# A change to a kernel

A Trainium2 kernel in raw Bass. Each change is traced through the code before it is run; then its result is given, and at the end why.

## The inputs

From the reference program:

~~~python
kernel_name = 'mk_decoder_postln_d2_seqx_r8_0d206c'
~~~

The reference program's inputs, by name, type and shape:

~~~text
x: float32 [2, 512, 128]
ctx_768: float32 [2, 32, 96]
mask_BxS2_bk0: bool [2, 32]
mask_BxS_bf1: bool [2, 512]
mask_BxS2_bf1: bool [2, 32]
L0_attn_W_in: float32 [512, 128]
L0_attn_conv_w: float32 [256, 1, 4]
L0_attn_conv_b: float32 [256]
L0_attn_W_gates: float32 [512, 256]
L0_attn_b_gates: float32 [512]
L0_attn_forget_base: float32 [256]
L0_attn_W_out: float32 [128, 256]
L0_attn_gamma1: float32 [128]
L0_attn_gamma2: float32 [128]
L0_attn_W_grow: float32 [512, 128]
L0_attn_W_shrink: float32 [128, 256]
L0_xattn_W_q: float32 [128, 512]
L0_xattn_W_k: float32 [96, 512]
L0_xattn_W_v: float32 [96, 512]
L0_xattn_W_o: float32 [512, 128]
L0_xattn_b_o: float32 [128]
L0_ffn_w_ln1: float32 [128]
L0_ffn_w_ln2: float32 [128]
L0_ffn_W_kvd: float32 [128, 32]
L0_ffn_W_qd: float32 [128, 32]
L0_ffn_W_ku: float32 [32, 64]
L0_ffn_W_qu: float32 [32, 64]
L0_ffn_W_vu: float32 [32, 128]
L0_ffn_W_ropeq: float32 [32, 64]
L0_ffn_W_ropek: float32 [128, 64]
L0_ffn_W_o: float32 [128, 128]
L0_ffn_Wg_s: float32 [128, 128]
L0_ffn_Wu_s: float32 [128, 128]
L0_ffn_Wd_s: float32 [128, 128]
L0_ffn_Wg_r: float32 [7, 128, 128]
L0_ffn_Wu_r: float32 [7, 128, 128]
L0_ffn_Wd_r: float32 [7, 128, 128]
L0_ffn_W_router: float32 [128, 7]
L0_ffn_routing_bias: float32 [7]
L1_attn_A: float32 [128, 16]
L1_attn_Wd: float32 [128, 128]
L1_attn_bd: float32 [128]
L1_attn_Wb: float32 [16, 128]
L1_attn_bb: float32 [16]
L1_attn_Wc: float32 [16, 128]
L1_attn_bc: float32 [16]
L1_xattn_Wq: float32 [128, 128]
L1_xattn_Wk: float32 [96, 128]
L1_xattn_Wv: float32 [96, 128]
L1_xattn_W_film_in: float32 [128, 256]
L1_xattn_b_film_in: float32 [256]
L1_xattn_W_film_out: float32 [128, 256]
L1_xattn_b_film_out: float32 [256]
L1_xattn_g_norm_in: float32 [128]
L1_xattn_b_norm_in: float32 [128]
L1_xattn_g_norm_out: float32 [128]
L1_xattn_b_norm_out: float32 [128]
L1_xattn_g_ffn: float32 [128]
L1_xattn_b_ffn: float32 [128]
L1_xattn_W1: float32 [128, 512]
L1_xattn_b1: float32 [512]
L1_xattn_W2: float32 [512, 128]
L1_xattn_b2: float32 [128]
L1_xattn_log_dt: float32 [128]
L1_xattn_A_re: float32 [128, 64]
L1_xattn_A_im: float32 [128, 64]
L1_xattn_C_re: float32 [128, 64]
L1_xattn_C_im: float32 [128, 64]
L1_xattn_D_skip: float32 [128]
L1_xattn_mod_gate: float32 []
L1_ffn_gate_w: float32 [8, 128]
L1_ffn_wg: float32 [8, 128, 176]
L1_ffn_wu: float32 [8, 128, 176]
L1_ffn_wd: float32 [8, 176, 128]
L1_ffn_swg: float32 [128, 352]
L1_ffn_swu: float32 [128, 352]
L1_ffn_swd: float32 [352, 128]
~~~

## The kernel

This version passes the check below. Parts that the changes do not touch are left out, as marked.

~~~python
import math
from contextlib import ExitStack
import concourse.bass as bass
import numpy as np
from concourse import mybir
F32 = mybir.dt.float32
BF16 = mybir.dt.bfloat16
U8 = mybir.dt.uint8
U32 = mybir.dt.uint32
ALU = mybir.AluOpType
ACT = mybir.ActivationFunctionType
X = mybir.AxisListType.X
B, T, D = 2, 512, 128
NT = T // 128
J = 32
CD = 96
H0, H1 = 8, 4
NH, HD = 16, 8
E0, E1 = 7, 8
U0 = E0 + 1
SH0 = 1
I1 = 176
SH1 = -(-2 * I1 // 128)
RB1 = E1 * I1 // 128
UB1 = SH1 + RB1
NS = 16
PA, PB_ = 16, 32
NF = 512
NFB = NF // 128
BIG = 2.0 ** 100
TWO_PI = 6.283184
ROUND = 1.5 * 2.0 ** 23
PRODUCTS = 6
ZROWS = 21
MROWS = PRODUCTS * HD + ZROWS
KROWS = MROWS + 3
def _ln(t):
    return [f"{t}.sq", f"{t}.l", f"{t}.r"]
_U = list(range(U0))
_N = list(range(NS))
_K = list(range(UB1))
PAIRS = range(NH // 2)
GROUPS, UNITS = NH // 4, 10
STAGE_ENDS = {3: 0, 7: 1, 9: 2}
PV_LAG, YC_LAG, YT_LAG = 2, 12, 14
def attention_events(n):
    out = []
    g, r = divmod(n - PV_LAG, UNITS)
    if g >= 0 and r in STAGE_ENDS:
        out.append(("pv", g, STAGE_ENDS[r]))
    g, r = divmod(n - YT_LAG, UNITS)
    if 0 <= g < GROUPS and r == 0:
        out.append(("yT", g, 0))
    return out
def unit_steps(k, units, shared, p):
    out = []
    if k < units:
        out += [f"{p}g{k}", f"{p}u{k}"]
        if k == shared:
            out += [f"{p}wt"]
        if k >= shared:
            out += [f"{p}w{k}"]
    return out + ([f"{p}d{k}"] if k else [])
LAG = YT_LAG - UNITS + 1
_ATT_PE = [x for n in range(GROUPS * UNITS + LAG)
           for x in ([f"su{n}"] if n < GROUPS * UNITS else [])
           + [f"pv{g}.{i}" if kind == "pv" else f"yT{g}" for kind, g, i in attention_events(n)]]
_ATT_ACT = [x for n in range(GROUPS * UNITS + LAG)
            for x in ([f"su{n}"] if n < GROUPS * UNITS else []) + ([f"yc{(n - YC_LAG) // UNITS}"]
                                                                   if n >= YC_LAG and (n - YC_LAG) % UNITS == 0 else [])]
SPLIT = ["kk", "qq", "kr", "qr", "kl", "ql"]
STEPS = {
    "pe": [
        "h1.ss", "z0", "z1", "z2", "z3", "g0", "g1", "g2", "g3", "rg", "h4.ss", "gr0", "gr1", "gr2", "gr3", "shr",
        "ln1.c", "ln1.v", "xa.s0", "xa.s1", "xa.t0", "xa.t1", "xa.o", "ln2.c", "ln2.v",
        "m1.ss", "lat", "kf", "q0", "q1", "v",
# ... lines 77 to 85 left out
    "act": [
        "h1.sq", "h1.l", "h1.r", "cv0", "cv1", "gg0", "gg1", "tf0", "tf1", "ti0", "ti1",
        "al0", "al1", "sa0", "sa1", "lb0", "lb1", "hb0", "hb1", "h4.sq", "h4.l", "h4.r", "gm0", "gm1", *_ln("ln1"),
        "xa.e0", "xa.e1", "xa.a0", "xa.a1", *_ln("ln2"), "m1.sq", "m1.l", "m1.n", "m1.m", "m1.r", "lat",
        "kh", "qh", "km", "qm", "v", "nmt", *_ATT_ACT, "yt",
        "f1.sq", "f1.l", "f1.n", "f1.m", "f1.r", *[x for u in _U for x in [f"sl{u}"] + ["wt"] * (u == SH0)], *_ln("ln3"),
        "bc", "ab", "ex", "sp", *[f"{n}{i}" for i in _N for n in ("aa", "bb")], *_ln("ln4"),
        *_ln("lni"), "xb.e", "lni.g", "xb.a", "s0", "s1", "s2", "s3", "xit", *_ln("lnf"), "lnf.g",
        "u0", "u1", "u2", "u3", *_ln("lno"), "lno.g", *_ln("ln5"), *[x for k in _K for x in [f"el{k}"] + ["wt1"] * (k == SH1)],
# ... lines 95 to 111 left out
_HALF = (0, 1)
STEPS_W = {
    "pe": ["kv", "m0", "v0", "k1", "m1", "f0", "f1", "kp", "kt", "kf0", "kf1",
           *[f"xf{c}{i}" for c in _HALF for i in _HALF]],
    "act": ["fb.a", "fb.e", "fb.l", "dt", "th", "sh", "sy", "kv0", "kv", "s1", "s2", "eP",
            "eQ", "sQ", "kp", "kl", "rt", "kf0", "kf1", "rt1"],
    "dve": ["km", "kb0", "kb1", "tm", *[f"z{i}" for i in range(1, 10)], *[f"a{i}" for i in range(1, 7)],
            "r1", "q1", "r2", "q2", "rQ0", "qQ0", "m0a", "m0b", "rQ1", "qQ1", "v0", "k1", "vr",
            "m1", "VF0", "VF1", "P",
# ... lines 121 to 127 left out
def steps_of(engine, lane):
    if lane == "w":
        return STEPS_W[engine]
    left_out = SPLIT if (engine, lane) in (("dve", 1), ("pool", 0)) else ()
    return [n for n in STEPS[engine] if n not in left_out]
def layouts():
    groups = {
# ... lines 135 to 140 left out
        "win": [("Win", 512)],
        "xa0": [("Wk", 512), ("Wv", 512), ("WqT", 512), ("Wo", 512), ("ctx", B * J)],
        "sq": [("Cm", 128), ("ones", 128), ("id", 128)],
        "mla": [("lat", 64), ("kx", 128), ("kr", 128), ("ks", 128), ("q", 128), ("qs", 128), ("v", 128), ("o", 128),
# ... lines 145 to 148 left out
        "s4d": [("Are", 128), ("Aim", 128), ("Cre", 128), ("Cim", 128), ("ldt", 128), ("lb", PB_), ("la", PA)],
        "dft": [("F", NT * 2 * NF), ("G", 2 * NF // 128 * T)],
        "ffn1": [("g", 128 * UB1), ("u", 128 * UB1), ("d", 128 * UB1)],
        "bf": [("id", 128), ("mS", 128), ("mT", 128), ("one", 128)],
        "sel0": [("s", 128 * E0)],
        "selA": [("s", 128 * 2 * NS)],
        "sel1": [("s", 128 * RB1)],
    }
    out = {}
    for g, items in groups.items():
        at, d = 0, {}
        for name, n in items:
            d[name] = (at, n)
            at += n
        out[g] = (d, at)
    return out
BF_GROUPS = ("bf", "sel0", "selA", "sel1")
def build(nc, dram, out):
    lay = layouts()
    with ExitStack() as ctx:
        def sb(name, shape, dt=F32):
            return ctx.enter_context(nc.sbuf_tensor(name, shape, dt))
        lanes = (0, 1, "w")
        sems = {(e, l): ctx.enter_context(nc.semaphore(f"{e}_steps_{l}")) for e in STEPS for l in lanes}
        order = {(e, l): steps_of(e, l) for e in STEPS for l in lanes}
        place = {k: {n: i + 1 for i, n in enumerate(v)} for k, v in order.items()}
        for k, v in order.items():
            assert len(place[k]) == len(v), k
        said = {k: 0 for k in order}
        def done(engine, lane, name):
            k = (engine, lane)
            assert place[k][name] == said[k] + 1, (k, name, "expected", order[k][said[k]])
            said[k] += 1
            return sems[k], 1
        def after(engine, lane, name):
            return sems[engine, lane], place[engine, lane][name]
        def splitter(b):
            return ("dve", "pool")[b]
        loads = {n: ctx.enter_context(nc.semaphore(f"load_{n}")) for n in
                 ["x0", "x1", "vec", "win", "hawk", "xa0", "sq", "mla", "moe0", "late", "s4d", "dft", "ffn1", "bf", "sel0",
                  "selA", "sel1", "km", "kr", "tm"]}
        stack = {(w, b): ctx.enter_context(nc.semaphore(f"stack_{w}{b}")) for w in "kqm" for b in range(B)}
        kshuf = ctx.enter_context(nc.semaphore("kernel_rows_moved"))
        stored = ctx.enter_context(nc.semaphore("stored"))
        PS = ctx.enter_context(nc.psum_tensor("PS", [128, 8, T], F32))
        RA = sb("RA", [128, lay["win"][1] + lay["hawk"][1] + lay["xa0"][1]])
        RR = sb("RR", [128, 16384])
        AR = [sb(f"AR{b}", [128, 16, T]) for b in range(B)]
        def flat(b, i, j):
            return AR[b][:, i:j, :].rearrange("p a t -> p (a t)")
        tiles = {}
        for g, (d, n) in lay.items():
            if g == "hawk":
                tiles[g] = RA[:, 0:n]
            elif g == "xa0":
                tiles[g] = RA[:, lay["hawk"][1]:lay["hawk"][1] + n]
            elif g == "win":
                at = lay["hawk"][1] + lay["xa0"][1]
                tiles[g] = RA[:, at:at + n]
            elif g == "moe0":
                tiles[g] = RA[:, 0:n]
            elif g == "sel0":
                at = lay["moe0"][1] + 1
                tiles[g] = RA[:, at:at + n // 2]
            elif g == "dft":
                tiles[g] = RR[:, 0:n]
            elif g == "ffn1":
                tiles[g] = RR[:, 8192:8192 + n]
            elif g == "selA":
                tiles[g] = RR[:, 13600:13600 + n // 2]
            elif g == "sel1":
                tiles[g] = RR[:, 15648:15648 + n // 2]
            elif g == "s4d":
                tiles[g] = flat(1, 14, 16)[:, 0:n]
            else:
                tiles[g] = sb(f"W_{g}", [128, n // (2 if g in BF_GROUPS else 1)])[:, :]
        def w(group, name, a=0, n=None):
            c, full = lay[group][0][name]
            t = tiles[group].bitcast(BF16) if group in BF_GROUPS else tiles[group]
            return t[:, c + a:c + a + (full if n is None else n)]
        def vec(name, i=0):
            return w("vec", name, i, 1)
        Xin = [sb(f"x_in{b}", [128, T]) for b in range(B)]
        kmask_w, krow_w, tmask_w = (sb("kmask", [128, B * H0 * J // 4], U32), sb("krow", [1, B * (H0 + H1) * J // 4], U32),
                                    sb("tmask", [128, B * NT // 4], U32))
# ... lines 234 to 242 left out
        VF = sb("VF", [128, B, 512])
# ... lines 244 to 246 left out
        stats = sb("stats", [128, B * 1024])
        parts48 = sb("parts", [128, B, NT, 48], BF16)
        spb = [parts48[:, b] for b in range(B)]
        wT = [sb(f"wT{b}", [48, T], BF16) for b in range(B)]
        Vaug = [sb(f"Vaug{b}", [128, NT, NH, HD + 1]) for b in range(B)]
        KL = sb("KL", [128, NT, 128])
        Kf = sb("Kf", [128, 2, NFB, 128])
        QT = RR[:, 0:4096].rearrange("p (d l) -> p d l", l=PB_)
        PT = RR[:, 4096:6144].rearrange("p (d l) -> p d l", l=PA)
        Ksb = RR[:, 6144:7168]
        Kdl = RR[:, 7168:7680]
        KV = [[RR[:, (2 * b + i) * 4096:(2 * b + i + 1) * 4096].bitcast(BF16).rearrange("p (h t) -> p h t", h=NH)
               for b in range(B)] for i in range(2)]
        Kst, Qst = KV
        P = [AR[s_][:, 11 + i, :] for s_ in range(2) for i in range(5)]
        XT = flat(0, 11, 13).rearrange("p (j b d) -> p j b d", j=NT, b=B)
        Yf = flat(1, 11, 15).rearrange("p (c f n) -> p c f n", c=2, f=NFB)
        Zt = flat(0, 13, 15).rearrange("p (c n) -> p c n", c=2)
        def A(b, i):
            return AR[b][:, i, :]
        def S(b, c, n):
            return stats[:, 1024 * b + c:1024 * b + c + n]
        def routing(c, n):
            return stats[:, c:c + n]
        def dct(i):
            return flat(1, 11, 14)[:, 128 * i:128 * i + 128]
        def tb(name):
            at, l = {"tQ": (6144, PB_), "rQ": (10240, PB_), "p1": (12288, PA), "p2": (14336, PA)}[name]
            n = 64 if name == "rQ" else 128
            return RR[:, at:at + n * l].rearrange("p (d l) -> p d l", l=l)
        def bank(i):
            return PS[:, i, :]
        def own(b, i):
            return PS[:, 4 * b + i, :]
        def grid(ap, k):
            return ap.rearrange("p (a k) -> p a k", k=k)
        def over(ap, shape, at):
            return ap.unsqueeze(at).to_broadcast(shape)
        half = [[flat(b, 8, 11)[:, 256 * i:256 * i + 256].bitcast(BF16) for i in range(6)] for b in range(B)]
        KP = [half[b][0:3] for b in range(B)]
        QP = [half[b][3:6] for b in range(B)]
        def split(engine, tt, b):
            engine.wait_ge(*after("dve", b, "q2"))
            tt(A(b, 5), A(b, 5), A(b, 6), ALU.add, (b, "kk"))
            tt(A(b, 4), A(b, 4), A(b, 1), ALU.add, (b, "qq"))
            engine.wait_ge(*after("act", b, "kh"))
            tt(A(b, 6), A(b, 5), KP[b][0], ALU.subtract, (b, "kr"))
            engine.wait_ge(*after("act", b, "qh"))
            tt(A(b, 1), A(b, 4), QP[b][0], ALU.subtract, (b, "qr"))
            engine.wait_ge(*after("act", b, "km"))
            tt(KP[b][2], A(b, 6), KP[b][1], ALU.subtract, (b, "kl"))
            engine.wait_ge(*after("act", b, "qm"))
            tt(QP[b][2], A(b, 1), QP[b][1], ALU.subtract, (b, "ql"))
        M1_BANKS = (3, 6, 7, 1)
        block = ctx.enter_context(nc.Block())
        @block.sync
        def _(sp):
            def load(name, dst, src=None):
                sp.dma_start(dst, dram[name] if src is None else src).then_inc(loads[name], 16)
            load("x0", Xin[0][:, :], dram["x"][:, 0:T])
            load("sq", tiles["sq"])
            load("vec", tiles["vec"])
            load("win", tiles["win"])
            load("x1", Xin[1][:, :], dram["x"][:, T:2 * T])
            load("s4d", tiles["s4d"])
            load("km", kmask_w[:, :])
            load("kr", krow_w[:, :])
            load("tm", tmask_w[:, :])
            load("xa0", tiles["xa0"])
            load("hawk", tiles["hawk"])
            load("late", tiles["late"])
            load("bf", tiles["bf"])
            load("mla", tiles["mla"])
            def parts(b, part):
                for which, dst, src, rows in (("k", Kst[b], KP[b], "hmhlhm"), ("q", Qst[b], QP[b], "hhmhlm")):
                    sp.wait_ge(*(after(splitter(b), b, f"{which}l") if part == "l"
                                 else after("act", b, f"{which}{part}")))
                    for c in range(PRODUCTS):
                        if rows[c] == part:
                            sp.dma_start(dst[c * HD:(c + 1) * HD, :, :], src["hml".index(part)])\
                                .then_inc(stack[which, b], 16)
            sp.wait_ge(*after("act", "w", "kp"))
            for a in range(PA):
                sp.dma_start(Kdl[:, PB_ * a:PB_ * a + PB_],
                             Ksb[a:128:32, :].rearrange("p (d l) -> p d l", l=PB_)).then_inc(kshuf, 16)
            for b in range(B):
                sp.wait_ge(*after("pe", "w", "kt"))
                if b == 0:
                    for q in range(B):
                        sp.dma_start(RR[PRODUCTS * HD:KROWS, 8192 * q:8192 * q + 4096], dram["ones"])\
                            .then_inc(stack["k", q], 16)
                        sp.dma_start(RR[PRODUCTS * HD:MROWS, 8192 * q + 4096:8192 * q + 8192],
                                     dram["ones"][0:ZROWS, :]).then_inc(stack["q", q], 16)
                for part in "hml":
                    parts(b, part)
            for b in range(B):
                sp.wait_ge(*after("pe", b, "xa.o"))
            load("moe0", tiles["moe0"])
            load("sel0", tiles["sel0"])
            for b in range(B):
                sp.wait_ge(*after("act", b, "nmt"))
                sp.dma_start(Qst[b][MROWS:KROWS, :, :], wT[b][:, :]).then_inc(stack["m", b], 16)
            for b in range(B):
                sp.wait_ge(*after("pe", b, f"su{GROUPS * UNITS - 1}"))
            load("selA", tiles["selA"])
            load("dft", tiles["dft"])
            load("ffn1", tiles["ffn1"])
            load("sel1", tiles["sel1"])
            for b in range(B):
                sp.wait_ge(*after("dve", b, "X6"))
                sp.dma_start(out[:, b * T:(b + 1) * T], Xin[b][:, :]).then_inc(stored, 16)
            sp.wait_ge(stored, 16 * B)
        @block.tensor
        def _(pe):
            mm, tr = nc.tensor.matmul, nc.tensor.transpose
            def layernorm(t, ready, i=0):
                for b in range(B):
                    pe.wait_ge(*after("dve", b, ready))
                    mm(own(b, i), w("sq", "Cm"), A(b, 0), start=True, stop=True).then_inc(*done("pe", b, f"{t}.c"))
                mean_squares(t, i + 1)
            def mean_squares(t, i):
                for b in range(B):
                    pe.wait_ge(*after("act", b, f"{t}.sq"))
                    mm(own(b, i), w("sq", "ones"), A(b, 1), start=True, stop=True).then_inc(*done("pe", b, f"{t}.v"))
            def squares(b, t, i):
                pe.wait_ge(*after("act", b, f"{t}.sq"))
                mm(own(b, i), w("sq", "ones"), A(b, 1), start=True, stop=True).then_inc(*done("pe", b, f"{t}.ss"))
            def kernel_products():
                pe.wait_ge(*after("dve", "w", "P"))
                pe.wait_ge(*after("pool", "w", "Q"))
                for i in range(32):
                    for q in range(4):
                        d = 32 * q + i
                        last = mm(bank(2 + i // 16)[32 * q:32 * q + PA, PB_ * (i % 16):PB_ * (i % 16) + PB_],
                                  PT[:, d, :], QT[:, d, :], start=True, stop=True)
                last.then_inc(*done("pe", "w", "kp"))
            ctxT = w("xa0", "ctx")
            pe.wait_ge(loads["sq"], 16)
            for b in range(B):
# ... lines 386 to 458 left out
            for b in range(B):
                for k in range(2):
                    pe.wait_ge(*after("dve", b, f"hm{k}"))
                    last = mm(own(b, 0), w("hawk", "Wsh", 128 * k, 128), A(b, 3 + k), start=(k == 0), stop=(k == 1))
                last.then_inc(*done("pe", b, "shr"))
# ... lines 464 to 497 left out
            for b in range(B):
                squares(b, "m1", 0)
            pe.wait_ge(*after("act", "w", "kl"))
            for b in range(B):
                pe.wait_ge(*after("dve", b, "xm"))
# ... lines 503 to 516 left out
                last.then_inc(*done("pe", b, "v"))
            def blocks(ap, which):
                step = which[-1] - which[0]
                return grid(ap, 128)[:, which[0]:which[-1] + 1:step or 1, :]
            def max_unit(b, pair, u):
                hs = (2 * pair, 2 * pair + 1)
                n = 5 * pair + "ABCDE".index(u)
                ring = bank(n % 3)
                if n >= 3:
                    pe.wait_ge(*after("dve", b, f"mx{(n - 3) // 5}.{'ABCDE'[(n - 3) % 5]}"))
                elif b:
                    pe.wait_ge(*after("dve", 0, f"mx{NH // 2 - 1}.E"))
                    if n == 0:
                        pe.wait_ge(*after("act", 0, "nmt"))
                segs = {"A": [(hs[0], 3, 0)], "B": [(hs[0], 2, 0), (hs[0], 0, 384)],
                        "C": [(hs[1], 3, 0)], "D": [(hs[1], 2, 0), (hs[1], 0, 384)],
                        "E": [(hs[0], 1, 0), (hs[1], 1, 256)]}[u]
                for h, qt, c in segs:
                    n_ = 128 * (qt + 1)
                    mm(ring[:, c:c + n_], Qst[b][0:MROWS, h, 128 * qt:128 * qt + 128], Kst[b][0:MROWS, h, 0:n_],
                       start=(qt, c) == segs[0][1:], stop=False)
                masked = {"A": [3], "B": [2, 3], "C": [3], "D": [2, 3], "E": [1, 3]}[u]
                last = mm(blocks(ring, masked), w("bf", "id"), over(w("bf", "mS"), [128, len(masked), 128], 1),
                          start=False, stop=True)
                last.then_inc(*done("pe", b, f"mx{pair}.{u}"))
            def stream(i):
                b, n = divmod(i, GROUPS * UNITS)
                if b < B:
                    g, r_ = divmod(n, UNITS)
                    if i == 0:
                        pe.wait_ge(stack["m", 0], 16)
                    if n == 0 and b:
                        pe.wait_ge(stack["m", 1], 16)
                    if i >= 3:
                        bb, m = divmod(i - 3, GROUPS * UNITS)
                        pe.wait_ge(*after("act", bb, f"su{m}"))
                    segs = ([(r_, 0, 0)] if r_ < 4 else [(r_ - 4, 1, 0), (r_ - 4, 3, 384)] if r_ < 8 else
                            [(2 * (r_ - 8), 2, 0), (2 * (r_ - 8) + 1, 2, 256)])
                    for j, kb, c in segs:
                        n_ = T - 128 * kb
                        o = bank(3 + i % 3)[:, c:c + n_]
                        h = 4 * g + j
                        mm(o, Kst[b][0:KROWS, h, 128 * kb:128 * kb + 128], Qst[b][0:KROWS, h, 128 * kb:T],
                           start=(c == 0), stop=False)
                    masked = [c // 128 for _, _, c in segs]
                    last = mm(blocks(bank(3 + i % 3), masked), w("bf", "id"),
                              over(w("bf", "mT"), [128, len(masked), 128], 1), start=False, stop=True)
                    last.then_inc(*done("pe", b, f"su{n}"))
                for lane in ((b, n), (b - 1, n + GROUPS * UNITS)):
                    if 0 <= lane[0] < B and (lane[1] < GROUPS * UNITS + LAG):
                        for kind, g, stage in attention_events(lane[1]):
                            (values if kind == "pv" else turn_values)(lane[0], g, stage)
            def values(b, g, stage):
                pe.wait_ge(*after("act", b, f"su{g * UNITS + {0: 3, 1: 7, 2: 9}[stage]}"))
                if stage == 0 and (g or b):
                    pe.wait_ge(*after("act", *((b, f"yc{g - 1}") if g else (b - 1, f"yc{GROUPS - 1}"))))
                for kb in ((0,), (1, 3), (2,))[stage]:
                    for j in range(4):
                        n_ = T - 128 * kb
                        u, c = {0: (j, 0), 1: (4 + j, 0), 3: (4 + j, 384), 2: (8 + j // 2, 256 * (j % 2))}[kb]
                        last = mm(bank(6)[32 * j:32 * j + HD + 1, 128 * kb:T], Vaug[b][:, kb, 4 * g + j, :],
                                  P[u][:, c:c + n_], start=(kb == 0), stop=(kb == 2))
                last.then_inc(*done("pe", b, f"pv{g}.{stage}"))
            def turn_values(b, g, _):
                pe.wait_ge(*after("act", b, f"yc{g}"))
                if g or b:
                    pe.wait_ge(*after("dve", *((b, f"y{g - 1}") if g else (b - 1, f"y{GROUPS - 1}"))))
                for t in range(NT):
                    last = tr(bank(7)[:, 128 * t:128 * t + 128], A(b, 6)[:, 128 * t:128 * t + 128], w("sq", "id"))
                last.then_inc(*done("pe", b, f"yT{g}"))
            def minus_max(b):
                pe.wait_ge(*after("dve", b, "nl"))
                for i in range(NT):
                    last = tr(bank(0).bitcast(BF16)[0:48, 128 * i:128 * i + 128], spb[b][:, i, :], w("bf", "id"))
                last.then_inc(*done("pe", b, "nmt"))
            def attention_out(b):
                pe.wait_ge(*after("dve", b, f"y{GROUPS - 1}"))
                for i in range(NT):
                    last = tr(own(b, 0)[:, 128 * i:128 * i + 128], A(b, 4)[:, 128 * i:128 * i + 128], w("sq", "id"))
                last.then_inc(*done("pe", b, "yt"))
            def project_out(b):
                pe.wait_ge(*after("act", b, "yt"))
                mm(own(b, 1), w("mla", "o"), A(b, 5), start=True, stop=True).then_inc(*done("pe", b, "mo"))
            pe.wait_ge(*after("act", 0, "v"))
            pe.wait_ge(*after("dve", 0, "q2"))
            pe.wait_ge(stack["k", 0], 16 * (PRODUCTS + 1))
            pe.wait_ge(stack["q", 0], 16 * (PRODUCTS + 1))
            for pair in PAIRS:
                for u in "ABCDE":
                    max_unit(0, pair, u)
            minus_max(0)
            pe.wait_ge(*after("act", 1, "v"))
            pe.wait_ge(*after("dve", 1, "q2"))
            pe.wait_ge(stack["k", 1], 16 * (PRODUCTS + 1))
            pe.wait_ge(stack["q", 1], 16 * (PRODUCTS + 1))
            total = GROUPS * UNITS
            for k in range(5 * NH // 2):
                max_unit(1, k // 5, "ABCDE"[k % 5])
                if k >= 6:
                    stream(k - 6)
            for i in range(total - 6, total - 2):
                stream(i)
            minus_max(1)
            def route(b, r, group, name, n, i):
                for t in range(NT):
                    last = mm(own(b, i)[:, n * t:n * t + n], A(b, 2)[:, 128 * t:128 * t + 128], w(group, name),
                              start=True, stop=True)
                last.then_inc(*done("pe", b, r))
            for i in range(total - 2, 2 * total + LAG):
                stream(i)
                if i == total + 14:
                    pe.wait_ge(*after("act", 1, "nmt"))
                    attention_out(0)
                if i == total + 17:
                    project_out(0)
                if i == total + 22:
                    squares(0, "f1", 0)
                if i == total + 35:
                    pe.wait_ge(loads["moe0"], 16)
                    pe.wait_ge(*after("dve", 0, "xf"))
                    route(0, "rt", "moe0", "r", E0, 2)
            attention_out(1)
            project_out(1)
            def turn_weights(b, name, ready, n, i):
                pe.wait_ge(*after("dve", "w", ready))
                for t in range(NT):
                    last = tr(own(b, i).bitcast(BF16)[0:n, 128 * t:128 * t + 128], spb[b][:, t, 0:n], w("bf", "id"))
                last.then_inc(*done("pe", b, name))
            def unit(b, k, units, shared, group, sel, e, x, p, silu, up, weighted, wl, wt):
                if k < units:
                    if k:
                        pe.wait_ge(*after("act", b, f"{silu}{k - 1}"))
                    mm(own(b, 0), w(group, "g", 128 * k, 128), x, start=True, stop=True)\
                        .then_inc(*done("pe", b, f"{p}g{k}"))
                    if k:
                        pe.wait_ge(*after("dve", b, f"{up}{k - 1}"))
                    mm(own(b, 1), w(group, "u", 128 * k, 128), x, start=True, stop=True)\
# ... lines 654 to 662 left out
                if k:
                    j = k - 1
                    pe.wait_ge(*after("dve", b, f"{weighted if j >= shared else up}{j}"))
                    mm(own(b, 3), w(group, "d", 128 * j, 128), A(b, 6 + j % 2), start=(j == 0), stop=(k == units))\
                        .then_inc(*done("pe", b, f"{p}d{k}"))
            def first_unit(b, k):
                unit(b, k, U0, SH0, "moe0", "sel0", E0, A(b, 2), "f", "sl", "hu", "hw", "wl", "wt")
# ... lines 670 to 715 left out
            def forward(o, c, f, rhs):
                for j in range(NT):
                    last = mm(o, w("dft", "F", 1024 * j + 512 * c + 128 * f, 128), rhs(j), start=(j == 0),
                              stop=(j == NT - 1))
                return last
# ... lines 721 to 784 left out
            def second_unit(b, k):
                unit(b, k, UB1, SH1, "ffn1", "sel1", E1, Xin[b][:, :], "e", "el", "eu", "ew", "wl1", "wt1")
# ... lines 787 to 801 left out
        def _(act):
            def f(out_, in_, func, step, bias=0.0, scale=1.0):
                nc.scalar.activation(out_, in_, func, bias=bias, scale=scale).then_inc(*done("act", *step))
            def layernorm(t, i=0):
                for b in range(B):
                    act.wait_ge(*after("pe", b, f"{t}.c"))
                    f(A(b, 1), own(b, i), ACT.Square, (b, f"{t}.sq"))
                for b in range(B):
                    act.wait_ge(*after("pe", b, f"{t}.v"))
                    f(A(b, 7), own(b, i + 1), ACT.Ln, (b, f"{t}.l"), scale=1.0 / D, bias=vec("eps"))
                    act.wait_ge(*after("act", b, f"{t}.l"))
                    f(A(b, 7), A(b, 7), ACT.Exp, (b, f"{t}.r"), scale=-0.5)
            def root_mean_square(t, i):
                for b in range(B):
                    act.wait_ge(*after("pe", b, f"{t}.ss"))
                    f(A(b, 7), own(b, i), ACT.Ln, (b, f"{t}.l"), scale=1.0 / D)
                    act.wait_ge(*after("act", b, f"{t}.l"))
                    f(A(b, 7), A(b, 7), ACT.Exp, (b, f"{t}.r"), scale=-0.5)
            def root_plus_eps(b, t, step):
                if step == "l":
                    act.wait_ge(*after("pe", b, f"{t}.ss"))
                    f(A(b, 7), own(b, 0), ACT.Ln, (b, f"{t}.l"), scale=1.0 / D)
                elif step == "n":
                    act.wait_ge(*after("act", b, f"{t}.l"))
                    f(A(b, 7), A(b, 7), ACT.Exp, (b, f"{t}.n"), scale=0.5)
                elif step == "m":
                    act.wait_ge(*after("act", b, f"{t}.n"))
                    f(A(b, 7), A(b, 7), ACT.Ln, (b, f"{t}.m"), bias=vec("eps"))
                else:
                    act.wait_ge(*after("act", b, f"{t}.m"))
                    f(A(b, 7), A(b, 7), ACT.Exp, (b, f"{t}.r"), scale=-1.0)
            def table(name):
                nc.scalar.preload_act_table_set(
                    {"exp": "natural_log_exp_and_others", "gelu": "gelu_and_others", "silu": "silu_and_others"}[name])
# ... lines 836 to 920 left out
            act.wait_ge(*after("pe", "w", "kt"))
            f(KL[:, :, :].rearrange("p j d -> p (j d)"), bank(3), ACT.Copy, ("w", "kl"))
            for b in range(B):
                for step in "lnmr":
                    root_plus_eps(b, "m1", step)
            for b in range(B):
                act.wait_ge(*after("pe", b, "lat"))
                f(A(b, 3)[0:64, :], own(b, 1)[0:64, :], ACT.Copy, (b, "lat"))
            for b in range(B):
                for whole, rest, parts, n in (("kk", "kr", KP[b], "k"), ("qq", "qr", QP[b], "q")):
                    act.wait_ge(*after(splitter(b), b, whole))
                    f(parts[0], A(b, {"k": 5, "q": 4}[n]), ACT.Copy, (b, f"{n}h"))
                for whole, rest, parts, n in (("kk", "kr", KP[b], "k"), ("qq", "qr", QP[b], "q")):
                    act.wait_ge(*after(splitter(b), b, rest))
                    f(parts[1], A(b, {"k": 6, "q": 1}[n]), ACT.Copy, (b, f"{n}m"))
                act.wait_ge(*after("pe", b, "v"))
                act.wait_ge(*after("pool", "w", f"va{b}"))
                f(Vaug[b][:, :, :, 0:HD], own(b, 3).rearrange("p (i h d) -> p i h d", i=NT, d=HD), ACT.Copy, (b, "v"))
            def parts_of_max(b):
                act.wait_ge(*after("pe", b, "nmt"))
                f(wT[b][0:48, :], bank(0).bitcast(BF16)[0:48, 0:T], ACT.Copy, (b, "nmt"))
            def stream(i):
                b, n = divmod(i, GROUPS * UNITS)
                if b < B:
                    act.wait_ge(*after("pe", b, f"su{n}"))
                    g, r_ = divmod(n, UNITS)
                    if g or b:
                        stage = 0 if r_ < 4 else 1 if r_ < 8 else 2
                        act.wait_ge(*after("pe", *((b, f"pv{g - 1}.{stage}") if g
                                                   else (b - 1, f"pv{GROUPS - 1}.{stage}"))))
                    f(P[r_], bank(3 + i % 3), ACT.Exp, (b, f"su{n}"))
                for lane, m in ((b, n - YC_LAG), (b - 1, n - YC_LAG + GROUPS * UNITS)):
                    if 0 <= lane < B and m % UNITS == 0 and 0 <= m < GROUPS * UNITS:
                        sums(lane, m // UNITS)
            def sums(b, g):
                act.wait_ge(*after("pe", b, f"pv{g}.2"))
                if g:
                    act.wait_ge(*after("pe", b, f"yT{g - 1}"))
                f(A(b, 6), bank(6), ACT.Copy, (b, f"yc{g}"))
# ... lines 960 to 964 left out
            def attention_out(b):
                act.wait_ge(*after("pe", b, "yt"))
                f(A(b, 5), own(b, 0), ACT.Copy, (b, "yt"))
            def squared(b):
                act.wait_ge(*after("dve", b, "x2a"))
                f(A(b, 1), A(b, 3), ACT.Square, (b, "f1.sq"))
# ... lines 971 to 979 left out
            squared(1)
            for step in "lnmr":
                root_plus_eps(1, "f1", step)
            for b in range(B):
                act.wait_ge(*after("dve", b, "lg"))
            f(routing(64, B * NT * E0), routing(0, B * NT * E0), ACT.Exp, ("w", "rt"), scale=-1.0)
            table("silu")
            def gates(units, shared, p, silu, up, wt, e):
                for k in range(units):
                    for b in range(B):
                        act.wait_ge(*after("pe", b, f"{p}g{k}"))
                        if k >= 2:
                            act.wait_ge(*after("dve", b, f"{up}{k - 2}"))
                        f(A(b, 4 + k % 2), own(b, 0), ACT.Silu, (b, f"{silu}{k}"))
                        if k == shared:
                            act.wait_ge(*after("pe", b, f"{p}wt"))
                            f(wT[b][0:3 * e, :], own(b, 2).bitcast(BF16)[0:3 * e, 0:T], ACT.Copy, (b, wt))
# ... lines 997 to 999 left out
            def scan_input(b, name):
# ... lines 1001 to 1006 left out
                elif name == "ex":
                    act.wait_ge(*after("act", b, "ab"))
                    f(A(b, 7), A(b, 7), ACT.Exp, (b, "ex"), scale=-1.0)
                else:
                    act.wait_ge(*after("act", b, "ex"))
                    f(A(b, 7), A(b, 7), ACT.Ln, (b, "sp"), bias=vec("one"))
            for b, name in ((0, "bc"), (0, "ab"), (0, "ex"), (1, "bc"), (0, "sp"), (1, "ab"), (1, "ex"), (1, "sp")):
                scan_input(b, name)
            for i in range(NS):
# ... lines 1016 to 1023 left out
            layernorm("ln4")
            def affine(b, t, src, dst, g, off):
                act.wait_ge(*after("dve", b, f"{t}.x"))
                f(A(b, dst), A(b, src), ACT.Identity, (b, f"{t}.g"), scale=vec(g), bias=vec(off))
            layernorm("lni")
            for b in range(B):
# ... lines 1030 to 1040 left out
            for b in range(B):
                for o, to in enumerate((4, 5, 6, 8)):
                    act.wait_ge(*after("pe", b, f"fl{o}"))
                    f(A(b, to), own(b, o), ACT.Identity, (b, f"s{o}"), bias=bfilm[:, o:o + 1])
            for b in range(B):
                act.wait_ge(*after("pe", b, "xit"))
# ... lines 1047 to 1068 left out
        def _(dve):
            def tt(out_, a, b_, op, step):
                nc.vector.tensor_tensor(out_, a, b_, op).then_inc(*done("dve", *step))
            def ts(out_, a, s1, s2, op0, op1, step):
                nc.vector.tensor_scalar(out_, a, s1, s2, op0, op1).then_inc(*done("dve", *step))
            def stt(out_, a, s1, b_, op0, op1, step):
                nc.vector.scalar_tensor_tensor(out_, a, s1, b_, op0, op1).then_inc(*done("dve", *step))
            def red(out_, a, op, step):
                nc.vector.tensor_reduce(out_, a, X, op).then_inc(*done("dve", *step))
            def inv(out_, a, step):
                nc.vector.reciprocal(out_, a).then_inc(*done("dve", *step))
            def mine(lane, name):
                dve.wait_ge(*after("dve", lane, name))
            def normed(b, t, name, i, x=None):
                dve.wait_ge(*after("act", b, f"{t}.r"))
                tt(Xin[b][:, :], own(b, i), A(b, 7), ALU.mult, (b, name))
            for n in ("km", "kr", "tm"):
                dve.wait_ge(loads[n], 16)
            nc.vector.tensor_copy(kmaskf, kmask).then_inc(*done("dve", "w", "km"))
            nc.vector.tensor_copy(krowb[:, :], krow).then_inc(*done("dve", "w", "kb0"))
            mine("w", "kb0")
# ... lines 1090 to 1092 left out
            def chain(prefix, op, *a):
                link[0] += 1
                op(*a, ("w", f"{prefix}{link[0]}"))
                mine("w", f"{prefix}{link[0]}")
# ... lines 1097 to 1113 left out
            chain("a", inv, dct(11), dct(11))
            def turns(t_, to, r_, ph, names):
                ts(r_, t_, vec(ph), ROUND, ALU.add, ALU.add, ("w", names[0]))
                mine("w", names[0])
                stt(to, r_, ROUND, t_, ALU.subtract, ALU.subtract, ("w", names[1]))
            dve.wait_ge(*after("act", "w", "sy"))
            chain("a", ts, dct(8), dct(3), -1.0, 1.0, ALU.mult, ALU.add)
            chain("a", inv, dct(8), dct(8))
            for b in range(B):
                for tap in (2, 1, 0):
                    for k in range(2):
                        if tap == 2:
                            dve.wait_ge(*after("act", b, f"cv{k}"))
                        else:
                            mine(b, f"cw{k}.{tap + 1}")
                        n = T - (3 - tap)
# ... lines 1130 to 1138 left out
            def turns_q(c):
                d = slice(64 * c, 64 * c + 64)
                turns(tb("tQ")[:, d, :], tb("tQ")[:, d, :], tb("rQ"), "phq", (f"rQ{c}", f"qQ{c}"))
            turns_q(0)
            mine("w", "km")
            dve.wait_ge(*after("pe", "w", "m0"))
            for par in range(2):
# ... lines 1146 to 1165 left out
            for c in range(B):
                last = nc.vector.tensor_copy(Vrep[:, 128 * c:128 * c + 128].rearrange("p (h g) -> p h g", g=J),
                                             over(bank(2)[:, 64 + J * c:64 + J * c + J], [128, H1, J], 1))
            last.then_inc(*done("dve", "w", "vr"))
            dve.wait_ge(*after("pe", "w", "m1"))
# ... lines 1171 to 1200 left out
            for b in range(B):
                for k in range(2):
                    dve.wait_ge(*after("act", b, f"gm{k}"))
                    dve.wait_ge(*after("pe", b, f"gr{2 + k}"))
                    tt(A(b, 3 + k), own(b, 2 + k), A(b, 3 + k), ALU.mult, (b, f"hm{k}"))
            for b in range(B):
                dve.wait_ge(*after("pe", b, "shr"))
# ... lines 1208 to 1210 left out
            for b in range(B):
                for p in range(2):
                    dve.wait_ge(*after("pe", b, f"xa.s{p}"))
                    red(S(b, 16 * p, 16), grid(own(b, p), J), ALU.max, (b, f"xa.m{p}"))
                    mine(b, f"xa.m{p}")
                    tt(grid(A(b, 2 + p), J), grid(own(b, p), J), over(S(b, 16 * p, 16), [128, 16, J], 2),
                       ALU.subtract, (b, f"xa.d{p}"))
            for b in range(B):
                for p in range(2):
# ... lines 1220 to 1223 left out
                    mine(b, f"xa.i{p}")
                    tt(grid(A(b, 2 + p), J), grid(A(b, 2 + p), J), over(S(b, 32 + 16 * p, 16), [128, 16, J], 2),
                       ALU.mult, (b, f"xa.p{p}"))
            for b in range(B):
# ... lines 1228 to 1243 left out
            def maxima(b, pair):
                h = 2 * pair
                m = S(b, 64, NT * NH).rearrange("p (t h) -> p t h", h=NH)
                for i, u in enumerate("ABCDE"):
                    ring = bank((5 * pair + i) % 3)
# ... lines 1249 to 1252 left out
                    elif u in "BD":
                        nc.vector.tensor_reduce(m[:, 2, hh:hh + 1], ring[:, 0:384], X, ALU.max)
                        red(m[:, 0, hh:hh + 1], ring[:, 384:512], ALU.max, (b, f"mx{pair}.{u}"))
                    else:
                        red(m[:, 1, h:h + 2], grid(ring, 256), ALU.max, (b, f"mx{pair}.{u}"))
            def split_max(b):
                mine(b, f"mx{NH // 2 - 1}.E")
                m = S(b, 64, NT * NH).rearrange("p (t h) -> p t h", h=NH)
                res = S(b, 128, NT * NH).rearrange("p (t h) -> p t h", h=NH)
                hi, mid, lo = (spb[b][:, :, NH * c:NH * c + NH] for c in range(3))
                ts(hi, m, -1.0, None, ALU.mult, ALU.bypass, (b, "nh"))
                mine(b, "nh")
                stt(res, m, -1.0, hi, ALU.mult, ALU.subtract, (b, "nr"))
                mine(b, "nr")
                nc.vector.tensor_copy(mid, res).then_inc(*done("dve", b, "nm"))
                mine(b, "nm")
                tt(lo, res, mid, ALU.subtract, (b, "nl"))
            def attended(b, g):
                dve.wait_ge(*after("pe", b, f"yT{g}"))
                o = bank(7).rearrange("p (t j e) -> p t j e", t=NT, e=32)
                r_ = S(b, 192 + 16 * g, 16).rearrange("p (t j) -> p t j", t=NT)
                inv(r_.unsqueeze(3), o[:, :, :, HD:HD + 1], (b, f"ri{g}"))
                mine(b, f"ri{g}")
                y = A(b, 4).rearrange("p (t g j d) -> p g t j d", t=NT, g=GROUPS, d=HD)[:, g]
                tt(y, o[:, :, :, 0:HD], r_.unsqueeze(3).to_broadcast([128, NT, 4, HD]), ALU.mult, (b, f"y{g}"))
            def attention_out(b):
                dve.wait_ge(*after("pe", b, "mo"))
                tt(A(b, 3), own(b, 1), Xin[b][:, :], ALU.add, (b, "x2a"))
                mine(b, "x2a")
                tt(A(b, 9), A(b, 3), Xin[b][:, :], ALU.add, (b, "x2x"))
            def normed_input(b):
                dve.wait_ge(*after("act", b, "f1.r"))
                stt(A(b, 2), A(b, 3), vec("wl2"), A(b, 7), ALU.mult, ALU.mult, (b, "xf"))
            def logits(b):
                dve.wait_ge(*after("pe", b, "rt"))
                tt(routing(NT * E0 * b, NT * E0), own(b, 2)[:, 0:NT * E0], w("vec", "rb"), ALU.add, (b, "lg"))
# ... lines 1289 to 1306 left out
            def pick(p, e, tri, t, guard, between):
# ... lines 1308 to 1346 left out
                tt(lo, grid(wr, e), mid, ALU.subtract, ("w", f"wl{t}"))
            def experts(first, last_, shared, p, s, up, weighted):
                for k in range(first, last_):
                    for b in range(B):
                        dve.wait_ge(*after("act", b, f"{s}{k}"))
                        dve.wait_ge(*after("pe", b, f"{p}u{k}"))
                        if k >= 2:
                            dve.wait_ge(*after("pe", b, f"{p}d{k - 1}"))
                        tt(A(b, 6 + k % 2), own(b, 1), A(b, 4 + k % 2), ALU.mult, (b, f"{up}{k}"))
                        if k >= shared:
                            dve.wait_ge(*after("pe", b, f"{p}w{k}"))
                            mine(b, f"{up}{k}")
                            tt(A(b, 6 + k % 2), own(b, 2), A(b, 6 + k % 2), ALU.mult, (b, f"{weighted}{k}"))
# ... lines 1360 to 1374 left out
            def parts_bc(b, n):
                return A(b, 3)[:, 0:256].bitcast(BF16)[0:n, :]
            def upper(b):
                dve.wait_ge(*after("act", b, "bc"))
                nc.vector.tensor_copy(parts_bc(b, 96), A(b, 2)[0:96, :]).then_inc(*done("dve", b, "bh"))
            def rest(b):
                mine(b, "bh")
                tt(A(b, 5)[0:64, :], A(b, 2)[0:64, :], parts_bc(b, 64), ALU.subtract, (b, "br"))
            def positive(b):
                dve.wait_ge(*after("pe", b, "de"))
                dve.wait_ge(*after("act", b, "ab"))
                ts(A(b, 8), own(b, 1), vec("bd"), 0.0, ALU.add, ALU.max, (b, "rl"))
            def middle(b):
                mine(b, "br")
                nc.vector.tensor_copy(parts_bc(b, 64), A(b, 5)[0:64, :]).then_inc(*done("dve", b, "bm"))
            def lower(b):
                mine(b, "bm")
                tt(parts_bc(b, 32), A(b, 5)[0:32, :], parts_bc(b, 32), ALU.subtract, (b, "bl"))
            def step_size(b):
                dve.wait_ge(*after("act", b, "sp"))
                mine(b, "rl")
                tt(A(b, 8), A(b, 8), A(b, 7), ALU.add, (b, "dl"))
# ... lines 1397 to 1449 left out
            for h in range(2):
                Kh = [Kf[:, c, 2 * h:2 * h + 2, :].unsqueeze(2).to_broadcast([128, 2, B, 128]) for c in range(2)]
                Xh = [bank(4 * h + 2 * c).rearrange("p (f b d) -> p f b d", f=2, b=B) for c in range(2)]
                Y = [Yf[:, c, 2 * h:2 * h + 2, :] for c in range(2)]
                Y4 = [y.rearrange("p f (b d) -> p f b d", b=B) for y in Y]
                Z4 = [Zt[:, c, :].rearrange("p (f b d) -> p f b d", f=2, b=B) for c in range(2)]
                Z = [Zt[:, c, :].rearrange("p (f n) -> p f n", f=2) for c in range(2)]
# ... lines 1457 to 1516 left out
        def _(pool):
            def tt(out_, a, b_, op, step):
                nc.gpsimd.tensor_tensor(out_, a, b_, op).then_inc(*done("pool", *step))
            def ts(out_, a, s1, s2, op0, op1, step):
                nc.gpsimd.tensor_scalar(out_, a, s1, s2, op0, op1).then_inc(*done("pool", *step))
            def mine(lane, name):
                pool.wait_ge(*after("pool", lane, name))
# ... lines 1524 to 1537 left out
            def spread(i, l):
                return dct(i).unsqueeze(2).to_broadcast([128, 128, l])
            def lags(name, l):
                return w("s4d", name).unsqueeze(1).to_broadcast([128, 128, l])
# ... lines 1542 to 1547 left out
            def chain(out_, a, b_, op):
                link[0] += 1
                if b_ is None:
                    ts(out_, a, op, None, ALU.mult, ALU.bypass, ("w", f"dc{link[0]}"))
                else:
                    tt(out_, a, b_, op, ("w", f"dc{link[0]}"))
                mine("w", f"dc{link[0]}")
# ... lines 1555 to 1599 left out
def lay_out(i):
# ... lines 1601 to 1603 left out
    def bf16_words(table):
        return (np.ascontiguousarray(table, f4).view(np.uint32) >> 16).astype(np.uint16).view(f4)
    def pack(group, parts):
        d, n = lay[group]
        out = np.zeros((128, n), f4)
        assert set(parts) == set(d), (group, set(parts) ^ set(d))
        for name, v in parts.items():
            c, m = d[name]
            r0, v = v if isinstance(v, tuple) else (0, v)
            v = np.asarray(v).reshape(v.shape[0], -1)
            assert v.shape[1] == m and v.dtype == f4, (group, name, v.shape, m, v.dtype)
            out[r0:r0 + v.shape[0], c:c + m] = v
        return bf16_words(out) if group in BF_GROUPS else out
    def cols(v):
        return v.reshape(-1, 128).T
    def rows(v):
        return v.reshape(-1, 128, v.shape[1]).transpose(1, 0, 2).reshape(128, -1)
    def full(v, n=1):
        return np.broadcast_to(np.asarray(v, f4).reshape(1, -1), (128, n)).astype(f4)
    def halves(x, y):
        return np.repeat(np.array([x, y], f4), 64)[:, None]
    def tri(e):
        return full(np.tril(np.ones((e, e), f4), -1), e * e)
# ... lines 1627 to 1629 left out
    out["vec"] = pack("vec", {
# ... lines 1631 to 1634 left out
        "bd": cols(a["L1_attn_bd"]), "bBC": np.tile(bbc, 3)[:, None], "gni": cols(a["L1_xattn_g_norm_in"]),
# ... lines 1636 to 1643 left out
        "rb": full(np.tile(a["L0_ffn_routing_bias"], NT), NT * E0), "tri0": tri(E0), "tri1": tri(E1)})
# ... lines 1645 to 1679 left out
    def experts(shared, routed):
        return np.concatenate([shared, routed.transpose(1, 0, 2).reshape(128, -1)], 1)
# ... lines 1682 to 1685 left out
    out["late"] = pack("late", {
        "Wd": a["L1_attn_Wd"].T, "WBC": np.tile(wbc, (1, 3)), "WqT": a["L1_xattn_Wq"].T, "Wk": a["L1_xattn_Wk"],
        "Wv": a["L1_xattn_Wv"], "film": np.concatenate([a["L1_xattn_W_film_in"], a["L1_xattn_W_film_out"]], 1),
        "W1": a["L1_xattn_W1"], "W2": rows(a["L1_xattn_W2"]), "gate": a["L1_ffn_gate_w"].T})
    twice = {k: np.tile(a[f"L1_xattn_{v}"].T, (2, 1)) for k, v in
# ... lines 1691 to 1694 left out
    F = np.concatenate([np.cos(theta), -np.sin(theta)], 1).astype(f4)
    G = (np.concatenate([np.cos(theta.T), -np.sin(theta.T)]) * (2 * 2 / (2 * T))).astype(f4)
    out["dft"] = pack("dft", {"F": rows(F), "G": rows(G)})
    def padded(v, axis):
        z = np.zeros([128 * SH1 - 2 * I1 if k == axis else n for k, n in enumerate(v.shape)], f4)
        return np.concatenate([v, z], axis)
# ... lines 1701 to 1707 left out
    out["sel0"] = pack("sel0", {"s": np.tile(np.repeat(np.eye(E0, dtype=f4), 128, 1), (3, 1))})
    out["selA"] = pack("selA", {"s": np.tile(np.repeat(np.eye(2 * NS, dtype=f4), 128, 1), (3, 1))})
    out["sel1"] = pack("sel1", {"s": np.tile(np.repeat(np.eye(E1, dtype=f4), I1, 1), (3, 1))})
    out["ones"] = bf16_words(np.repeat(np.array([0] * ZROWS + [1] * 3, f4)[:, None], NH * T, 1))
    def heads(m, h):
        return np.repeat(m.reshape(B, 1, J), h, 1).reshape(1, -1)
# ... lines 1714 to 1721 left out
def kernel(**inputs):
    import concourse.bacc as bacc
    from concourse.bass_utils import run_bass_kernel_spmd as run
    arrays = lay_out(inputs)
    nc = bacc.Bacc("TRN2", target_bir_lowering=False, num_devices=1)
    dram = {n: nc.dram_tensor(f"in_{n}", v.shape, mybir.dt.from_np(v.dtype), kind="ExternalInput").ap()
            for n, v in arrays.items()}
    out = nc.dram_tensor("out", (D, B * T), F32, kind="ExternalOutput").ap()
    build(nc, dram, out)
    r = run(nc, [{f"in_{n}": v for n, v in arrays.items()}], core_ids=[0])
    return np.ascontiguousarray(r.results[0]["out"].T).reshape(B, T, D)
~~~

## The check

Each version is built for the chip and then run in the instruction-level simulator with its race detector on. The run must end, and the outputs must be finite and agree with the reference within bounds. A version can fail by a data race, a semaphore race, a deadlock, NaN or inf, wrong values, a read of memory that it has not written, or a refusal by the build. The simulator fills memory that was never written with NaN and refuses most reads of bytes that still belong to an earlier tile.

## Change 1, to the kernel above

~~~diff
--- before.py
+++ after.py
@@ -31,6 +31,7 @@
 TWO_PI = 6.283184
 ROUND = 1.5 * 2.0 ** 23
 PRODUCTS = 6
+STACK_DMAS = 3
 ZROWS = 21
 MROWS = PRODUCTS * HD + ZROWS
 KROWS = MROWS + 3
@@ -188,6 +189,9 @@
                  ["x0", "x1", "vec", "win", "hawk", "xa0", "sq", "mla", "moe0", "late", "s4d", "dft", "ffn1", "bf", "sel0",
                   "selA", "sel1", "km", "kr", "tm"]}
         stack = {(w, b): ctx.enter_context(nc.semaphore(f"stack_{w}{b}")) for w in "kqm" for b in range(B)}
+        draft = {(w, b): ctx.enter_context(nc.semaphore(f"draft_{w}{b}")) for w in "kq" for b in range(B)}
+        dblock = {(w, b): nc.dram_tensor(f"draft_{w}{b}", (PRODUCTS, HD * NH * T), BF16, kind="Internal").ap()
+                  for w in "kq" for b in range(B)}
         kshuf = ctx.enter_context(nc.semaphore("kernel_rows_moved"))
         stored = ctx.enter_context(nc.semaphore("stored"))
         PS = ctx.enter_context(nc.psum_tensor("PS", [128, 8, T], F32))
@@ -317,14 +321,29 @@
             load("late", tiles["late"])
             load("bf", tiles["bf"])
             load("mla", tiles["mla"])
-            def parts(b, part):
-                for which, dst, src, rows in (("k", Kst[b], KP[b], "hmhlhm"), ("q", Qst[b], QP[b], "hhmhlm")):
-                    sp.wait_ge(*(after(splitter(b), b, f"{which}l") if part == "l"
-                                 else after("act", b, f"{which}{part}")))
-                    for c in range(PRODUCTS):
-                        if rows[c] == part:
-                            sp.dma_start(dst[c * HD:(c + 1) * HD, :, :], src["hml".index(part)])\
-                                .then_inc(stack[which, b], 16)
+            def staged(which, b, part, at, step):
+                src = {"k": KP, "q": QP}[which][b]["hml".index(part)]
+                n = len(range(*at))
+                place = dblock[which, b][at[0]:at[1]:at[2], :].rearrange("c (p t) -> p c t", t=T)
+                sp.wait_ge(*step)
+                sp.dma_start(place, over(src, [128, n, T], 1)).then_inc(draft[which, b], 16)
+            def stacked(which, b, first, last, landed):
+                sp.wait_ge(draft[which, b], 16 * landed)
+                rows_ = dblock[which, b][first:last, :].rearrange("c (d n) -> (c d) n", d=HD)
+                to = {"k": Kst, "q": Qst}[which][b][first * HD:last * HD, :, :]
+                sp.dma_start(to.rearrange("r h t -> r (h t)"), rows_).then_inc(stack[which, b], 16)
+            def parts(b):
+                staged("k", b, "h", (0, 6, 2), after("act", b, "kh"))
+                staged("q", b, "h", (0, 2, 1), after("act", b, "qh"))
+                staged("q", b, "h", (5, 6, 1), after("act", b, "qh"))
+                staged("k", b, "m", (1, 5, 2), after("act", b, "km"))
+                staged("q", b, "m", (2, 4, 1), after("act", b, "qm"))
+                staged("k", b, "l", (5, 6, 1), after(splitter(b), b, "kl"))
+                staged("q", b, "l", (4, 5, 1), after(splitter(b), b, "ql"))
+                stacked("k", b, 0, 4, 2)
+                stacked("q", b, 0, 4, 3)
+                stacked("k", b, 4, 6, 3)
+                stacked("q", b, 4, 6, 4)
             sp.wait_ge(*after("act", "w", "kp"))
             for a in range(PA):
                 sp.dma_start(Kdl[:, PB_ * a:PB_ * a + PB_],
@@ -337,8 +356,7 @@
                             .then_inc(stack["k", q], 16)
                         sp.dma_start(RR[PRODUCTS * HD:MROWS, 8192 * q + 4096:8192 * q + 8192],
                                      dram["ones"][0:ZROWS, :]).then_inc(stack["q", q], 16)
-                for part in "hml":
-                    parts(b, part)
+                parts(b)
             for b in range(B):
                 sp.wait_ge(*after("pe", b, "xa.o"))
             load("moe0", tiles["moe0"])
@@ -599,16 +617,16 @@
                 mm(own(b, 1), w("mla", "o"), A(b, 5), start=True, stop=True).then_inc(*done("pe", b, "mo"))
             pe.wait_ge(*after("act", 0, "v"))
             pe.wait_ge(*after("dve", 0, "q2"))
-            pe.wait_ge(stack["k", 0], 16 * (PRODUCTS + 1))
-            pe.wait_ge(stack["q", 0], 16 * (PRODUCTS + 1))
+            pe.wait_ge(stack["k", 0], 16 * STACK_DMAS)
+            pe.wait_ge(stack["q", 0], 16 * STACK_DMAS)
             for pair in PAIRS:
                 for u in "ABCDE":
                     max_unit(0, pair, u)
             minus_max(0)
             pe.wait_ge(*after("act", 1, "v"))
             pe.wait_ge(*after("dve", 1, "q2"))
-            pe.wait_ge(stack["k", 1], 16 * (PRODUCTS + 1))
-            pe.wait_ge(stack["q", 1], 16 * (PRODUCTS + 1))
+            pe.wait_ge(stack["k", 1], 16 * STACK_DMAS)
+            pe.wait_ge(stack["q", 1], 16 * STACK_DMAS)
             total = GROUPS * UNITS
             for k in range(5 * NH // 2):
                 max_unit(1, k // 5, "ABCDE"[k % 5])
~~~

### Trace

1. The hunks in order.
 - Hunk 1: new constant `STACK_DMAS = 3`.
 - Hunk 2: four semaphores `draft[k/q, b]`, and four Internal DRAM blocks `dblock`, bf16, (6, HD·NH·T).
 - Hunk 3: `parts(b, part)` becomes `staged` (SBUF `KP`/`QP` to DRAM), `stacked` (DRAM to `Kst`/`Qst`) and a fixed list `parts(b)`. It touches `draft`, `dblock` and `stack`.
 - Hunk 4: the loop `for part in "hml"` becomes one call `parts(b)`.
 - Hunk 5: PE waits on `stack["k"/"q", b]` drop from 16·(PRODUCTS+1) = 112 to 16·3 = 48.

2. Does the constant match the number of increments? On `stack["k", b]` the `dram["ones"]` load adds 16, and `stacked` rows 0:4 and 4:6 add 32, total 48. `stack["q", b]` likewise gets one ones load and two stacked loads, total 48. `stack["m", b]` is a separate semaphore, still awaited at 16. The PE waits are for the full total, so no subset of increments meets them.

3. Do the blocks have the right shape? NH = 16 and HD = 8, so one block holds 8·16·512 = 65536 elements. `rearrange("c (p t) -> p c t", t=T)` gives p = 128, c = n, t = 512. The source is `KP[b][i]`, 256 fp32 columns bitcast to 512 bf16 on 128 partitions, spread by `over(src, [128, n, T], 1)` to [128, n, 512]. n is 3 for (0, 6, 2), 2 for (1, 5, 2) and (2, 4, 1) and (0, 2, 1), and 1 for the rest. Shapes agree. The repeat is in the source; the Trainium skill allows a DMA source to repeat. Each DRAM element is named once. No dtype cast occurs, so an SP DMA is legal.

4. Is the row layout preserved? Partition p = 16·d + h lands at p·512. The read is `"c (d n) -> (c d) n"` with d = 8, n = 8192, so row 8c + d holds heads 0..15 in order, 512 positions each. The destination is rows `first * HD:last * HD`: 0:32 then 32:48, with free extent 16·512 = 8192. That equals the former copy from [128, T] into [8, 16, T]. The SBUF destination has partitions in dim 0 only.

5. Are the products the same? The removed strings were k `hmhlhm`, q `hhmhlm`: pairs hh, mh, hm, lh, hl, mm. The new k blocks: h at 0, 2, 4; m at 1, 3; l at 5, giving `hmhmhl`. The new q blocks: h at 0, 1, 5; m at 2, 3; l at 4, giving `hhmmlh`. Pairs: hh, mh, hm, mm, hl, lh. The same six products in another order; the sum over contraction rows differs only in rounding order. All six blocks are written on each side, so no block stays unwritten once everything has landed.

6. Are the sources ready when `staged` issues? Each call waits on its producer: `kh`, `qh`, `km`, `qm` on ACT, then `kl` and `ql` on the splitter. The second q h call waits for `qh` again, which already holds. ACT order for a lane is kh, qh, km, qm, and `split` issues kl then ql; none of these waits on `stack` or `draft` in the printed lines. SP now waits for `ql` of lane 0 before stacking, and its own DMAs supply all draft counts, so no cycle forms.

7. Is destination reuse still ordered? The wait on `("pe", "w", "kt")` precedes `parts(b)`, as it preceded the old copies. `KP`/`QP` live in slots 8..10 of `AR[b]`, whose slot 9 is rewritten at `x2x`. The last stacked calls wait for draft k 48 and q 64, the full totals, before issuing, and PE waits for their landing, so the half reads are finished well before `x2x`. The ones rows start at row 48, apart from rows 0:48.

8. Do the draft waits name particular DMAs? For b = 0, k, the issues on `draft["k", 0]` are:
 - h into blocks 0, 2, 4: +16.
 - m into blocks 1, 3: +16.
 - l into block 5: +16.
 All three precede `stacked("k", b, 0, 4, 2)`, which executes `sp.wait_ge(draft[which, b], 16 * landed)` with 32. Up to 48 can arrive. The load then reads blocks 0..3, written by h and m. Does a count of 32 mean h and m landed?

9. A count of 32 can be h's 16 plus l's 16, with none of m's, or a mixture of partial increments. Is l issued only once m has landed? Its gate is `after(splitter(b), b, "kl")`. `kl` waits on ACT `km`, which makes m's source, not on the m transfer. No `draft` wait stands between the m and l issues. Does the shared SP queue order them? The Trainium skill's DMA page says completion is not FIFO per issuing engine, and that two DMAs in flight sharing one semaphore can let a wait pass before the earlier one has landed. Hence the wait at 32 can be met by different increments, and the read of blocks 1 and 3 is not ordered after the m write.

10. The q side, middle wait: the four issues are h (0, 1), h (5), m (2, 3), l (4), total 64. `stacked("q", b, 0, 4, 3)` waits for 48 and reads blocks 0..3. The two h transfers and l already make 48, with m in flight. The same fault. For b = 1 both repeat on their own semaphores.

11. The last waits: k 4:6 waits for 48 = 3·16 and q 4:6 for 64 = 4·16. These are full totals, so blocks 4 and 5 are certainly landed. They come after the first stacked loads have been issued and do not repair them. The earlier `load` calls have one semaphore per transfer, and `kshuf` receives one stream; its waits are in left-out lines and are not needed here.

12. Weighing: shapes, product set, stack totals and buffer reuse hold. The first fault met is the partial wait on `draft["k", 0]` at 32, with 48 in flight, followed by the q wait at 48 of 64. As values the result may well be right when transfers happen to finish in issue order, but the wait is ambiguous on every schedule. The DRAM read of `dblock` against the m write is the consequence of that wait, so a data race is the second reading. The forecast is a semaphore race, with some chance that a detector accepting queue order lets it through.

Verdict before the run: it fails with a semaphore race (chance of passing: 21 in 100).

### Result

The version failed with a semaphore race.

~~~text
SemaphoreRace: SP (I-103) waits for semaphore $138 draft_k0 >= 32, which can be met by SP (I-89) (incremented it to 16), SP (I-95) (incremented it to 32) and also by SP (I-95) (incremented it to 32), SP (I-99) (incremented it to 48): on hardware the wait may pass after either.
~~~

## Trying a fix

Steps 8 and 9 found this fault: I-103 is `stacked("k", b, 0, 4, 2)` for b = 0, and I-89, I-95 and I-99 are the h, m and l transfers on `draft_k0`. Step 10's q wait needs the same cure: issue each l after its partial wait.

~~~diff
--- before.py
+++ after.py
@@ -339,8 +339,8 @@
                 staged("k", b, "m", (1, 5, 2), after("act", b, "km"))
                 staged("q", b, "m", (2, 4, 1), after("act", b, "qm"))
+                stacked("k", b, 0, 4, 2)
+                stacked("q", b, 0, 4, 3)
                 staged("k", b, "l", (5, 6, 1), after(splitter(b), b, "kl"))
                 staged("q", b, "l", (4, 5, 1), after(splitter(b), b, "ql"))
-                stacked("k", b, 0, 4, 2)
-                stacked("q", b, 0, 4, 3)
                 stacked("k", b, 4, 6, 3)
                 stacked("q", b, 4, 6, 4)
~~~

At the partial waits only 32 can have been issued on `draft["k", b]` and 48 on `draft["q", b]`, so each wait needs every increment in flight; the l increments follow the wait on SP. The last waits still take full totals of 48 and 64, and the `stack` totals stay 48. No printed producer of `kl` or `ql` waits for the stacks, so no cycle forms. The remaining risk is a hidden fault in the DRAM round trip or the new rounding order. Chance of passing: 88 in 100.

The patched version passed the check.

The run confirms that the reordered `parts(b)` passes the check; the patched version was not run on a chip. The patch cures the fault and keeps the two-stage copy. It gives up issuing l while h and m are still landing, and k's l also waits behind q's partial wait. The q half of the reorder was not tested alone, so the run does not prove it separately. The check found no other fault in it.

## Why change 1 failed

The rule is in the Trainium skill's DMA page: completion is not FIFO per issuing engine, and two DMAs in flight on one semaphore can satisfy a wait early. A chip could be harmed too: the message says that on hardware the wait may pass after either. The first passing kernel had no `draft` stage, and PE waited on `stack` for its full total of 112.

The trace in hindsight. The forecast was right. Steps 8 and 9 decided it and hold. The message gives m+l as the alternative; step 9's h+l is another of the same kind. Step 10's q case is not named by the message; the patched version keeps its wait at 48 but issues the q l transfer after it. The shapes, layout, reordered products and stack totals of 48 in steps 2 to 5 are supported by the patched version, which keeps them. Step 12's remark that values might come out right was not tested by a run.

To carry over. When several DMAs share a completion semaphore, compare each wait with every increment that may have been issued on it by then. A wait below that total does not identify which transfers landed, even on one queue, unless each increment that it does not count is ordered after those that it counts. So order the later transfers after the wait or after the landing of the transfers it counts, or give the group it needs its own semaphore.
